# A change to a kernel

A Trainium2 kernel in raw Bass. Each change is traced through the code before it is run; then its result is given, and at the end why.

## The inputs

From the reference program:

~~~python
kernel_name = 'mk_sandwich_d1_jaxref_r8_ff4c01'
_drawn_inputs = setup_inputs
def setup_inputs(seed: int=0):
    np.random.seed(seed)
    _w = jnp.asarray
    def _L0_attn_setup():
        import jax, jax.numpy as jnp
        import numpy as np
        B, S, EMB = (2, 256, 512)
        NHEADS, KVHEADS, HEAD_D = (32, 8, 128)
        SPLITS = (NHEADS * HEAD_D, KVHEADS * HEAD_D, KVHEADS * HEAD_D)
        key = jax.random.key(seed)
        k1, k2, k3 = jax.random.split(key, 3)
        q = jax.random.normal(k1, (B, S, EMB), dtype=jnp.float32)
        w_qkv = jax.random.normal(k2, (sum(SPLITS), EMB), dtype=jnp.float32) * 0.02
        w_dense = jax.random.normal(k3, (EMB, NHEADS * HEAD_D), dtype=jnp.float32) * 0.02
        return {'q': q, 'w_qkv': w_qkv, 'w_dense': w_dense}
    _L0_attn_in = _L0_attn_setup()
    def _L0_ffn_setup():
        import jax, jax.numpy as jnp
        import numpy as np
        BS = 128
        FP8_MAX = 448.0
        def act_quant(x):
            T, K = x.shape
            xb = x.reshape(T, K // BS, BS)
            amax = jnp.max(jnp.abs(xb), axis=-1)
            scale = amax / FP8_MAX + 1e-12
            xq = (xb / scale[:, :, None]).reshape(T, K)
            return (xq, scale)
        def linear_dsv3(x, wq, w_scale):
            T, K = x.shape
            N = wq.shape[0]
            xq, xs = act_quant(x)
            xdq = (xq.reshape(T, K // BS, BS) * xs[:, :, None]).reshape(T, K)
            wdq = (wq.reshape(N // BS, BS, K // BS, BS) * w_scale[:, None, :, None]).reshape(N, K)
            return xdq @ wdq.T
        key = jax.random.key(seed)
        ks = jax.random.split(key, 4)
        DIM, INTER = (512, 1792)
        def make_qweight(k, n, m):
            w = jax.random.normal(k, (n, m), dtype=jnp.float32) * 0.02
            wb = w.reshape(n // BS, BS, m // BS, BS)
            amax = jnp.max(jnp.abs(wb), axis=(1, 3))
            scale = amax / FP8_MAX + 1e-12
            wq = (wb / scale[:, None, :, None]).reshape(n, m)
            return (wq, scale)
        x = jax.random.normal(ks[0], (2, 128, DIM), dtype=jnp.float32)
        w1, w1_scale = make_qweight(ks[1], INTER, DIM)
        w3, w3_scale = make_qweight(ks[2], INTER, DIM)
        w2, w2_scale = make_qweight(ks[3], DIM, INTER)
        return {'x': x, 'w1': w1, 'w1_scale': w1_scale, 'w3': w3, 'w3_scale': w3_scale, 'w2': w2, 'w2_scale': w2_scale}
    _L0_ffn_in = _L0_ffn_setup()
    _d = {'L0_attn_q': _L0_attn_in['q'], 'L0_attn_w_qkv': _L0_attn_in['w_qkv'], 'L0_attn_w_dense': _L0_attn_in['w_dense'], 'L0_ffn_w1': _L0_ffn_in['w1'], 'L0_ffn_w1_scale': _L0_ffn_in['w1_scale'], 'L0_ffn_w3': _L0_ffn_in['w3'], 'L0_ffn_w3_scale': _L0_ffn_in['w3_scale'], 'L0_ffn_w2': _L0_ffn_in['w2'], 'L0_ffn_w2_scale': _L0_ffn_in['w2_scale']}
    _x0 = _d['L0_attn_q']
    _d['L0_attn_q'] = jax.random.normal(jax.random.fold_in(jax.random.key(seed), 1), (1, 1024, 512), dtype=_x0.dtype)
    del _x0
    return _d
def setup_inputs(seed=0):
    import zlib
    import numpy as np
    out = dict(_drawn_inputs(seed))
    spreads = {}
    factors = {}
    for name, (base, spread) in spreads.items():
        noise = np.random.default_rng([zlib.crc32(name.encode()), seed]).standard_normal(out[name].shape)
        drawn = base * np.exp(spread * noise) if base else spread * noise
        out[name] = jnp.asarray(drawn.astype(out[name].dtype))
    for name, factor in factors.items():
        out[name] = (out[name] * factor).astype(out[name].dtype)
    return out
~~~

## The kernel

This version passes the check below. Parts that the changes do not touch are left out, as marked.

~~~python
from contextlib import ExitStack
import concourse.bass as bass
from concourse import mybir
F32 = mybir.dt.float32
F32R = mybir.dt.float32r
ALU = mybir.AluOpType
ACT = mybir.ActivationFunctionType
AXX = mybir.AxisListType.X
P = 128
BANK = 512
NEG = -1.0e38
EPS = 1e-5
FP8_MAX = 448.0
SCALE_FLOOR = 1e-12
def sandwich_kernel(nc, x, w_attn, w_dense, w_up, w_down, s_up, s_down, out):
    S, D = x.shape
    G = w_attn.shape[0]
    KT = D // P
    WC = w_attn.shape[3]
    HG = WC // P - 2
    NT = S // P
    NH = S // BANK
    C = w_up.shape[0]
    CW = w_up.shape[3] // 2
    CB = CW // P
    SCALE = float(P) ** -0.5
    K_COL, V_COL = HG * P, (HG + 1) * P
# ... lines 28 to 53 stand in the diff
        def sem(name):
            return ctx.enter_context(nc.semaphore(name))
        xnT_hi = sb("xnT_hi", [P, KT, S], F32R)
        xnT_lo_at = nc.sbuf_base
        xnT = [xnT_hi, sb("xnT_lo", [P, KT, S], F32R)]
        w = [sb(f"w_{p}", [P, KT, WC], F32R) for p in ("hi", "lo")]
        qT = [sb(f"qT_{p}", [P, HG, S], F32R) for p in ("hi", "lo")]
        kT = [sb(f"kT_{p}", [P, S], F32R) for p in ("hi", "lo")]
        v = [sb(f"v_{p}", [P, NT, P], F32R) for p in ("hi", "lo")]
        wd = [sb(f"wd_{p}", [P, HG, D], F32R) for p in ("hi", "lo")]
        pT = [sb(f"pT_{p}", [P, NT, BANK], F32R) for p in ("hi", "lo")]
        oT = [sb(f"oT_{p}", [P, BANK], F32R) for p in ("hi", "lo")]
        probs = sb("probs", [P, HG, S])
        vt = sb("vt", [P, BANK])
        xt = probs[:].rearrange("p h (u d) -> p (h u) d", d=D)
# ... lines 69 to 71 left out
        ident = sb("ident", [P, P])
# ... lines 73 to 75 left out
        lsum = sb("lsum", [P, HG])
        rsum = sb("rsum", [P, HG])
        st = sb("st", [P, NT, 6])
        mv = sb("mv", [P, NT, 2])
        mv1 = sb("mv1", [P, NT, 2])
        rstd = sb("rstd", [P, NT])
        rstd1 = sb("rstd1", [P, NT])
        half = sb("half", [P, 1])
# ... lines 84 to 90 left out
        xn1T = [xnT_hi[:], pT[1][:].rearrange("p j c -> p (j c)").rearrange("p (k s) -> p k s", k=KT)]
# ... lines 92 to 94 left out
        raw_w = raw[:].rearrange("p (k c) -> p k c", k=KT)
        raw_wd = raw[:, 0:HG * D].rearrange("p (h d) -> p h d", h=HG)
        UPC = KT * 2 * CW
        raw_up = raw[:, 0:UPC].rearrange("p (k c) -> p k c", k=KT)
        raw_down = raw[:, UPC:UPC + CB * D].rearrange("p (k d) -> p k d", k=CB)
        psS = ctx.enter_context(nc.psum_tensor("psS", [P, 2, S], F32))
        psT = ctx.enter_context(nc.psum_tensor("psT", [P, 2, BANK], F32))
        psOY = ctx.enter_context(nc.psum_tensor("psOY", [P, 2, BANK], F32))
# ... lines 103 to 108 stand in the diff
        out_done = sem("out_done")
        raw_free = sem("raw_free")
        const_ready = sem("const_ready")
# ... lines 112 to 114 left out
        w_ready = sem("w_ready")
        wd_ready = sem("wd_ready")
        stat_x, stat_y, stat_x1, stat_fin = (sem(f"stat_{n}") for n in ("x", "y", "x1", "fin"))
        rstd_x, rstd_y, rstd_x1, rstd_fin = (sem(f"rstd_{n}") for n in ("x", "y", "x1", "fin"))
        own_step = sem("own_step")
        xn_ready = sem("xn_ready")
        xn1_ready = sem("xn1_ready")
        t_full = sem("t_full")
        t_hi = sem("t_hi")
        t_done = sem("t_done")
        s_full = sem("s_full")
        s_done = sem("s_done")
        e_done = sem("e_done")
        r_done = sem("r_done")
        p_ready = sem("p_ready")
        o_full = sem("o_full")
        o_hi = sem("o_hi")
        o_done = sem("o_done")
        y_full = sem("y_full")
# ... lines 134 to 147 left out
        d_done = sem("d_done")
        z_ready = sem("z_ready")
        fin_ready = sem("fin_ready")
# ... lines 151 to 170 stand in the diff
            sp.dma_start(raw_wd, w_dense[0]).then_inc(wd_in, 16)
            with sp.Fori(0, G - 1) as g:
                sp.wait_ge(raw_free, 2 * g + 2)
                sp.dma_start(raw_w, w_attn[g + 1]).then_inc(w_in, 16)
                sp.wait_ge(raw_free, 2 * g + 3)
                sp.dma_start(raw_wd, w_dense[g + 1]).then_inc(wd_in, 16)
            sp.wait_ge(raw_free, 2 * G)
            sp.dma_start(raw_up, w_up[0]).then_inc(ffn_in, 16)
            sp.dma_start(raw_down, w_down[0]).then_inc(ffn_in, 16)
            sp.wait_ge(t_full, T_LAST)
# ... lines 181 to 191 left out
        def _(pool):
            STEP_GROUP = KT + HG
            STEP_FFN = G * STEP_GROUP
            PIECES = KT + CB
            def inverse_root(rs, means, i, stat, done):
                pool.wait_ge(stat, i + 1)
                nc.gpsimd.tensor_tensor(rs[:, i:i + 1], means[:, i, 1:2], half[:], ALU.pow).then_inc(done, 1)
            def split(parts, source, step, done):
                wait_apart()
                nc.gpsimd.tensor_scalar(parts[0], source, 1.0, 1.0, ALU.mult, ALU.mult).then_inc(pool_step, 1)
                pool.wait_ge(pool_step, step)
# ... lines 203 to 210 stand in the diff
                                        ALU.mult, ALU.mult).then_inc(p_ready, 1)
            def split_projections(g, k):
                split([t[:, k, :] for t in w], raw_w[:, k, :], g * STEP_GROUP + k + 1, w_ready)
                if k == KT - 1:
                    pool.wait_ge(w_ready, g * KT + KT)
                    pool.sem_inc(raw_free, 1)
            def split_dense(g):
                pool.wait_ge(wd_in, 16 * g + 16)
                for h in range(HG):
                    split([t[:, h, :] for t in wd], raw_wd[:, h, :], g * STEP_GROUP + KT + h + 1, wd_ready)
                pool.wait_ge(wd_ready, g * HG + HG)
                pool.sem_inc(raw_free, 1)
            def prepare(c, slot, k):
                if k < KT:
                    source, parts = raw_up[:, k, :], [t[:, k, 0:2 * CW] for t in (w, qT)[slot]]
                    table, at, n, done = s_up_b, c * (KT * 2 * CB) + k * 2 * CB, 2 * CB, up_ready
                else:
                    source, parts = raw_down[:, k - KT, :], [t[:, slot * CB + k - KT, :] for t in wd]
                    table, at, n, done = s_down_b, c * (CB * D // P) + (k - KT) * (D // P), D // P, down_ready
                blocks = source.rearrange("p (n c) -> p n c", c=P)
                scales = table[:, bass.ds(at, n)].unsqueeze(2).broadcast_to([P, n, P])
                step = STEP_FFN + c * (2 * PIECES) + 2 * k
                nc.gpsimd.tensor_tensor(blocks, blocks, scales, ALU.mult).then_inc(pool_step, 1)
                pool.wait_ge(pool_step, step + 1)
                split(parts, source, step + 2, done)
                if k == PIECES - 1:
                    pool.wait_ge(up_ready, c * KT + KT)
                    pool.wait_ge(down_ready, c * CB + CB)
                    pool.sem_inc(raw_free, 1)
# ... lines 240 to 268 left out
            nc.gpsimd.memset(half[:], -0.5).then_inc(const_ready, 1)
            nc.gpsimd.memset(ident[:], 0.0).then_inc(const_ready, 1)
            nc.gpsimd.memset(mask[:], 0.0).then_inc(const_ready, 1)
            pool.wait_ge(const_ready, 3)
            nc.gpsimd.affine_select(out=ident[:], in_=ident[:], compare_op=ALU.not_equal, fill=1.0, base=0,
                                    pattern=[[-1, P]], channel_multiplier=1).then_inc(const_ready, 1)
            nc.gpsimd.affine_select(out=mask[:, S - P:S], in_=mask[:, S - P:S], compare_op=ALU.is_ge, fill=NEG,
                                    base=0, pattern=[[-1, P]], channel_multiplier=1).then_inc(const_ready, 1)
            nc.gpsimd.memset(y[:], 0.0).then_inc(const_ready, 1)
# ... lines 278 to 332 stand in the diff
                        pool.wait_ge(ffn_in, 64)
                    if n <= PIECES:
                        prepare(1, 1, n - 1)
# ... lines 336 to 339 left out
            feed_forward_chunk(C - 1, 0, False)
            for s in range(NT - 2, NT + 1):
# ... lines 342 to 399 stand in the diff
                    hi_of_hidden(n - 2, n % 2)
            with act.Fori(0, (C - 1) // 2) as r:
# ... lines 402 to 407 left out
        def _(dve):
            own = [0]
            def link(instruction):
                own[0] += 1
                instruction.then_inc(own_step, 1)
# ... lines 413 to 490 stand in the diff
            def residual(s):
                i = ORDER[s]
                dve.wait_ge(rstd_y, s + 1)
                link(normalise(y[:, i, :], y[:, i, :], mv, rstd, s))
                dve.wait_ge(x_in[i], 32)
                link(nc.vector.tensor_tensor(x1[:, i, :], x1[:, i, :], y[:, i, :], ALU.add))
                statistics(x1[:, i, :], s, mv1, stat_x1)
            def scaled_norm(s):
                i, slot = ORDER[s], s % 2
                dve.wait_ge(rstd_x1, s + 1)
                link(normalise(y[:, i, :], x1[:, i, :], mv1, rstd1, s))
                link(block_max(y[:, i, :], amax[:, slot, :]))
                link(block_scale(qs[:, slot, :], amax[:, slot, :]))
                nc.vector.reciprocal(qr[:, slot, :], qs[:, slot, :]).then_inc(scaled, 1)
# ... lines 505 to 519 left out
            def lo_of_hidden(n, slot):
                dve.wait_ge(ht_hi, n + 1)
                lo_part(hT[1][:, slot, :], psS[:, slot, BANK:BANK + CW], hT[0][:, slot, :]).then_inc(ht_done, 1)
            def add_down(n, s, first):
                dve.wait_ge(d_full, n + 1)
                tile, bank = y[:, ORDER[s], :], psOY[:, s % 2, :]
                if first:
                    nc.vector.tensor_copy(tile, bank).then_inc(d_done, 1)
                else:
                    nc.vector.tensor_tensor(tile, bank, tile, ALU.add).then_inc(d_done, 1)
# ... lines 530 to 568 stand in the diff
                    lo_of_hidden(n - 2, n % 2)
                if n >= 3:
# ... lines 571 to 596 left out
        def _(pe):
            def product(dst, pieces, **flags):
                terms = [t for lhs, rhs in pieces for t in split_passes(lhs, rhs)]
# ... lines 600 to 633 stand in the diff
                    last = product(psS[:, h % 2, at + key:at + key + cols],
# ... lines 635 to 658 stand in the diff
                    if s == 0:
                        pe.wait_ge(wd_ready, g * HG + HG)
                terms = split_passes([t[:, h * P:(h + 1) * P] for t in oT], [t[:, h, :] for t in wd])
                for k, (a, b) in enumerate(terms):
# ... lines 663 to 702 stand in the diff
                product(psS[:, slot, 0:BANK], [([t[:, m, i * P:(i + 1) * P] for t in xn1T], [t[:, m, :] for t in up])
                                               for m in range(KT)]).then_inc(gu_full, 1)
            def turn_hidden(n, slot):
# ... lines 706 to 708 left out
                for m in range(CB):
                    last = nc.tensor.transpose(psS[:, slot, BANK + m * P:BANK + (m + 1) * P],
                                               h_sb[:, slot, m * P:(m + 1) * P], ident[:])
                last.then_inc(ht_full, 1)
            def down(n, slot, weights):
# ... lines 714 to 716 left out
                product(psOY[:, slot, :], [([t[:, slot, m * P:(m + 1) * P] for t in hT],
                                            [t[:, weights * CB + m, :] for t in wd])
# ... lines 719 to 736 stand in the diff
                        pe.wait_ge(s_done, G * NT * HG + 2)
                    pe.wait_ge(t_done, T_ATT + n)
                    gate_up(n - 1, (n - 1) % 2, ORDER[n - 1], up_place[0])
                if n >= 3:
                    if n == 3:
                        pe.wait_ge(down_ready, CB)
                        pe.wait_ge(y_done, G * NT + 1)
# ... lines 744 to 760 left out
def kernel(L0_attn_q, L0_attn_w_qkv, L0_attn_w_dense, L0_ffn_w1, L0_ffn_w1_scale, L0_ffn_w3, L0_ffn_w3_scale,
# ... lines 762 to 766 left out
    S, D = x.shape
    KT, G, HG, C = D // P, 8, 4, 7
# ... lines 769 to 772 left out
    w_attn = rows.reshape(G, (HG + 2) * P, KT, P).transpose(0, 3, 2, 1)
# ... lines 774 to 776 left out
    CW = F // C
    CB = CW // P
# ... lines 779 to 784 left out
    arrays, args = {}, []
# ... lines 786 to 793 left out
~~~

## The check

Each version is built for the chip and then run in the instruction-level simulator with its race detector on. The run must end, and the outputs must be finite and agree with the reference within bounds. A version can fail by a data race, a semaphore race, a deadlock, NaN or inf, wrong values, a read of memory that it has not written, or a refusal by the build. The simulator fills memory that was never written with NaN and refuses most reads of bytes that still belong to an earlier tile.

## Change 1, to the kernel above

~~~diff
--- before.py
+++ after.py
@@ -28,26 +28,80 @@
     TPB = BANK // P
     assert D == BANK and HG == TPB and HG * P == D and C % 2 == 1 and 2 * CW == BANK and NH == 2
     ORDER = [t for a in range(NT // 2) for t in (a, NT - 1 - a)]
-    PROJECTIONS = [("K", 0), ("VT", 0), ("Q", 0, 0), ("V", 0), ("Y",), ("Q", 0, 1), ("Q", 0, 2), ("Q", 0, 3),
-                   ("K", 1), ("VT", 1), ("Q", 1, 0), ("S", 0), ("S", 1), ("V", 1), ("S", 2), ("S", 3),
-                   ("E", 0), ("E", 1), ("Q", 1, 1), ("E", 2), ("E", 3), ("Q", 1, 2), ("Q", 1, 3)]
-    T_PRO = NT
-    T_OF = {what: k for k, what in enumerate(p for p in PROJECTIONS if p[0] not in "SEY")}
-    VT_USES = [T_OF["VT", half] for half in range(NH)]
     def p_banks(s):
         return (ORDER[s] + TPB) // TPB
-    T_P = [len(T_OF)]
-    for s in range(NT):
-        T_P.append(T_P[-1] + HG * p_banks(s))
-    T_GROUP = T_P[NT]
-    T_ATT = T_PRO + G * T_GROUP
-    H_GROUP = T_GROUP - NH
-    T_LAST = T_PRO + (G - 1) * T_GROUP + T_P[0]
-    assert T_PRO % 2 == 0 and T_GROUP % 2 == 0
-    def hi_count(k):
-        return k + 1 - sum(k > u for u in VT_USES)
-    def p_use(s, h, b):
-        return T_P[s] + b * HG + h
+    def step_items(s, last):
+        items, following, two = [], s < NT - 1, p_banks(s) == 2
+        shares = [[], [0], [1], [2, 3]] if following else [[], [], [0, 1], [2, 3]]
+        for h in range(HG):
+            items.append(("P", s, 0, h))
+            if following:
+                items.append(("S", s + 1, h))
+            elif h == 1 and not last:
+                items.append(("K", 0))
+            if following and h >= 1:
+                items.append(("E", s + 1, h - 1))
+            if s >= 1:
+                items += [("Y", s - 1, head) for head in shares[h]]
+            if last and h == 1 and s >= 2:
+                items.append(("NB", s - 2))
+            if last and h == 2 and s >= 3:
+                items.append(("NC", s - 3))
+        if not following and not last:
+            items.append(("Q", 0, 0))
+        if two:
+            for h in range(HG):
+                items.append(("P", s, 1, h))
+                if following and h == 0:
+                    items.append(("E", s + 1, HG - 1))
+                items.append(("PV", s, h))
+        items += [("PV", s, j) for j in range(HG if two else 0, ORDER[s] + 1)]
+        if s >= 1:
+            items.append(("A", s - 1))
+            if last:
+                items.append(("NA", s - 1))
+        items.append(("O", s))
+        if following and not two:
+            items.append(("E", s + 1, HG - 1))
+        if 1 <= s <= KT:
+            items.append(("W", s - 1))
+        return items
+    ENDING = [("K", 1), ("S", 0, 0), ("VT", 1), ("S", 0, 1), ("Q", 1, 0), ("V", 1), ("S", 0, 2), ("S", 0, 3),
+              ("E", 0, 0), ("E", 0, 1), ("Q", 1, 1), ("E", 0, 2), ("E", 0, 3), ("Q", 1, 2), ("Q", 1, 3)]
+    PROLOGUE = [*(("X", i) for i in range(TPB)), ("K", 0), ("X", 4), ("Q", 0, 0), ("X", 5), ("VT", 0), ("X", 6),
+                ("Q", 0, 1), ("X", 7), ("V", 0), ("Q", 0, 2), ("Q", 0, 3)] + ENDING
+    GROUP = ([item for s in range(NT) for item in step_items(s, False)]
+             + [("VT", 0), ("Q", 0, 1), ("V", 0), *(("Y", NT - 1, h) for h in range(HG)), ("D",), ("Q", 0, 2),
+                ("Q", 0, 3), ("A", NT - 1)] + ENDING)
+    LAST_GROUP = [item for s in range(NT) for item in step_items(s, True)]
+    def turns(items):
+        return [item for item in items if item[0] in ("X", "K", "Q", "VT", "V", "P")]
+    def copies(items):
+        return [item for item in turns(items) if item[0] != "VT"]
+    class Part:
+        def __init__(self, items, g, uses, hi_copies):
+            self.items, self.g, self.uses, self.hi_copies = items, g, uses, hi_copies
+            self.first = items is PROLOGUE
+            self.turn = {item: k for k, item in enumerate(turns(items))}
+            self.copy = {item: k for k, item in enumerate(copies(items))}
+        def bank(self, item):
+            return self.turn[item] % 2
+        def use(self, item):
+            return self.uses + self.turn[item]
+        def hi(self, item):
+            return self.hi_copies + self.copy[item] + 1
+    T_PRO, T_GROUP = len(turns(PROLOGUE)), len(turns(GROUP))
+    H_PRO, H_GROUP = len(copies(PROLOGUE)), len(copies(GROUP))
+    T_LAST = T_PRO + (G - 1) * T_GROUP
+    T_ATT = T_LAST + len(turns(LAST_GROUP))
+    H_ATT = H_PRO + (G - 1) * H_GROUP + len(copies(LAST_GROUP))
+    assert T_PRO % 2 == 0 and T_GROUP % 2 == 0 and T_ATT % 2 == 0
+    def prologue():
+        return Part(PROLOGUE, -1, 0, 0)
+    def group(g):
+        return Part(GROUP, g, T_GROUP * g + T_PRO, H_GROUP * g + H_PRO)
+    def last_group():
+        return Part(LAST_GROUP, G - 1, T_LAST, H_PRO + (G - 1) * H_GROUP)
     with ExitStack() as ctx:
         def sb(name, shape, dt=F32):
             return ctx.enter_context(nc.sbuf_tensor(name, shape, dt))
@@ -103,6 +157,7 @@
         psO, psY = psOY[:, 0, :], psOY[:, 1, :]
         x_in = [sem(f"x_in{i}") for i in range(NT)]
         scales_in = sem("scales_in")
+        w0_in = [sem(f"w0_in{k}") for k in range(KT)]
         w_in = sem("w_in")
         wd_in = sem("wd_in")
         ffn_in = sem("ffn_in")
@@ -151,20 +206,37 @@
         block = ctx.enter_context(nc.Block())
         def score_offset(i):
             return P if (i + 1) * P > BANK and (i + 1) * P % BANK == P else 0
-        def banks_of(s):
-            return [(b, h) for b in range(p_banks(s)) for h in range(HG)]
-        def p_piece(t, s, h, b):
-            return t[:, b * TPB:min((b + 1) * TPB, ORDER[s] + 1), h * P:(h + 1) * P]
+        def softmax_count(part, s, h):
+            return (part.g + (1 if s == 0 else 0)) * (NT * HG) + s * HG + h + 1
+        def behind(item):
+            back = {len(turns(p)) - 1 - turns(p).index(item) for p in (PROLOGUE, GROUP)}
+            assert len(back) == 1
+            return back.pop()
+        def tile_of(t, i):
+            return t[:, :, i * P:(i + 1) * P]
+        def free_size(ap):
+            return ap.shape[1] * (ap.shape[2] if len(ap.shape) == 3 else 1)
+        def turned(item):
+            kind, *a = item
+            if kind == "X":
+                return [tile_of(t, a[0]) for t in xnT]
+            if kind == "K":
+                return [t[:, a[0] * BANK:(a[0] + 1) * BANK] for t in kT]
+            if kind == "Q":
+                return [t[:, a[1], a[0] * BANK:(a[0] + 1) * BANK] for t in qT]
+            if kind == "V":
+                return [t[:, a[0] * TPB:(a[0] + 1) * TPB, :] for t in v]
+            s, b, h = a
+            return [t[:, b * TPB:min((b + 1) * TPB, ORDER[s] + 1), h * P:(h + 1) * P] for t in pT]
         def split_passes(a, b):
             (a_hi, a_lo), (b_hi, b_lo) = a, b
             return [(a_hi, b_hi), (a_hi, b_lo), (a_lo, b_hi)]
         @block.sync
         def _(sp):
-            sp.dma_start(xt[:, 0, :], x[0:P, :]).then_inc(x_in[0], 16)
-            sp.dma_start(xt[:, 1, :], x[P:2 * P, :]).then_inc(x_in[1], 16)
-            sp.dma_start(raw_w, w_attn[0]).then_inc(w_in, 16)
-            for i in range(2, NT):
+            for i in range(NT):
                 sp.dma_start(xt[:, i, :], x[i * P:(i + 1) * P, :]).then_inc(x_in[i], 16)
+                if i < KT:
+                    sp.dma_start(raw_w[:, i, :], w_attn[0][:, i, :]).then_inc(w0_in[i], 16)
             for table, source in ((s_up_b, s_up), (s_down_b, s_down)):
                 sp.dma_start(table[:], source.broadcast_to([P, source.shape[1]])).then_inc(scales_in, 16)
             sp.wait_ge(raw_free, 1)
@@ -203,8 +275,8 @@
                 nc.gpsimd.tensor_tensor(parts[1], source, parts[0].bitcast(F32), ALU.subtract).then_inc(done, 1)
             def wait_apart():
                 pool.sem_inc(pool_passed, 1)
-            def norm_head(g, s, h):
-                pool.wait_ge(r_done, g * (NT * HG) + s * HG + h + 1)
+            def norm_head(part, s, h):
+                pool.wait_ge(r_done, softmax_count(part, s, h))
                 wait_apart()
                 cols = (ORDER[s] + 1) * P
                 nc.gpsimd.tensor_scalar(probs[:, h, 0:cols], probs[:, h, 0:cols], rsum[:, h:h + 1], 1.0,
@@ -278,55 +350,53 @@
             for i in range(NT):
                 inverse_root(rstd, mv, i, stat_x, rstd_x)
                 if i < KT:
-                    if i == 0:
-                        pool.wait_ge(w_in, 16)
+                    pool.wait_ge(w0_in[i], 16)
                     split_projections(0, i)
             split_dense(0)
             for h in range(HG):
-                norm_head(0, 0, h)
+                norm_head(prologue(), 0, h)
             with pool.Fori(0, G - 1) as g:
-                for s in range(NT - 1):
-                    for h in range(HG):
-                        norm_head(g, s + 1, h)
-                    if s == 1:
-                        pool.wait_ge(w_in, 16 * g + 32)
-                        pool.wait_ge(t_full, T_PRO + g * T_GROUP + T_P[0])
-                    if 1 <= s <= KT:
-                        split_projections(g + 1, s - 1)
-                pool.wait_ge(y_full, g * NT + NT)
-                split_dense(g + 1)
-                for h in range(HG):
-                    norm_head(g + 1, 0, h)
+                part = group(g)
+                for kind, *args in part.items:
+                    if kind == "E":
+                        norm_head(part, *args)
+                    elif kind == "W":
+                        if args == [0]:
+                            pool.wait_ge(w_in, 16 * g + 16)
+                            pool.wait_ge(t_full, part.uses)
+                        split_projections(g + 1, *args)
+                    elif kind == "D":
+                        pool.wait_ge(y_full, g * NT + NT)
+                        split_dense(g + 1)
             def residual_roots(s):
                 inverse_root(rstd1, mv1, s, stat_x1, rstd_x1)
             def quantise_tile(s):
                 pool.wait_ge(scaled, s + 1)
                 quantise(y[:, ORDER[s], :], qs[:, s % 2, :], qr[:, s % 2, :], xn1_ready)
-            for s in range(NT):
-                for h in range(HG):
-                    if s < NT - 1:
-                        norm_head(G - 1, s + 1, h)
-                    if h == 1 and s >= 2:
-                        residual_roots(s - 2)
-                    if h == 2 and s >= 3:
-                        quantise_tile(s - 3)
-                if s >= 1:
-                    inverse_root(rstd, mv, s - 1, stat_y, rstd_y)
-                if s == 1:
-                    pool.wait_ge(scales_in, 32)
-                    pool.wait_ge(ffn_in, 32)
-                    pool.wait_ge(t_full, T_LAST)
-                if 1 <= s <= KT:
-                    prepare(0, 0, s - 1)
+            part = last_group()
+            for kind, *args in part.items:
+                if kind == "E":
+                    norm_head(part, *args)
+                elif kind == "W":
+                    if args == [0]:
+                        pool.wait_ge(scales_in, 32)
+                        pool.wait_ge(ffn_in, 32)
+                        pool.wait_ge(t_full, T_LAST)
+                    prepare(0, 0, *args)
+                elif kind == "NA":
+                    inverse_root(rstd, mv, *args, stat_y, rstd_y)
+                elif kind == "NB":
+                    residual_roots(*args)
+                elif kind == "NC":
+                    quantise_tile(*args)
             inverse_root(rstd, mv, NT - 1, stat_y, rstd_y)
             for n in range(NT + 1):
                 if n < 2:
                     residual_roots(NT - 2 + n)
                 if n < 3:
                     quantise_tile(NT - 3 + n)
-                if n == 0:
-                    for k in range(KT, PIECES):
-                        prepare(0, 0, k)
+                if n < CB:
+                    prepare(0, 0, KT + n)
                 if n >= 1:
                     quantise_hidden(n - 1, (n - 1) % 2)
                     if n == 1:
@@ -342,58 +412,40 @@
                 finish(s)
         @block.scalar
         def _(act):
-            def hi_of_turn(dst, g, k):
-                act.wait_ge(t_full, g * T_GROUP + T_PRO + k + 1)
-                src = psT[:, k % 2, :]
-                if dst.shape[1:] != src.shape[1:]:
-                    src = psT[:, k % 2, 0:dst.shape[1] * P].rearrange("p (a b) -> p a b", b=P)
+            def hi_of_turn(dst, bank, count):
+                act.wait_ge(t_full, count)
+                src = psT[:, bank, 0:free_size(dst)]
+                if len(dst.shape) == 3:
+                    src = src.rearrange("p (a b) -> p a b", b=P)
                 nc.scalar.copy(dst, src).then_inc(t_hi, 1)
-            def exponentials(g, s, h):
-                act.wait_ge(s_done, g * (NT * HG) + 2 + s * HG + h + 1)
+            def exponentials(part, s, h):
+                act.wait_ge(s_done, 2 + softmax_count(part, s, h))
                 row = probs[:, h, 0:(ORDER[s] + 1) * P]
                 nc.scalar.activation(row, row, ACT.Exp, bias=negmax[:, h:h + 1], scale=-1.0,
                                      accum_out=lsum[:, h:h + 1]).then_inc(e_done, 1)
-            def projections(g):
-                for what in PROJECTIONS:
-                    kind, args = what[0], what[1:]
-                    if kind == "K":
-                        hi_of_turn(kT[0][:, args[0] * BANK:(args[0] + 1) * BANK], g, T_OF[what])
-                    elif kind == "Q":
-                        hi_of_turn(qT[0][:, args[1], args[0] * BANK:(args[0] + 1) * BANK], g, T_OF[what])
-                    elif kind == "V":
-                        hi_of_turn(v[0][:, args[0] * TPB:(args[0] + 1) * TPB, :], g, T_OF[what])
+            def attention(part):
+                for item in part.items:
+                    kind, *args = item
+                    if item in part.copy:
+                        hi_of_turn(turned(item)[0], part.bank(item), part.use(item) + 1)
                     elif kind == "E":
-                        exponentials(g, 0, args[0])
-            def steps(g):
-                for s in range(NT):
-                    for b, h in banks_of(s):
-                        hi_of_turn(p_piece(pT[0], s, h, b), g, p_use(s, h, b))
-                        if s < NT - 1 and b == 0 and h >= 1:
-                            exponentials(g, s + 1, h - 1)
-                        if s < NT - 1 and (b, h) == (0, HG - 1):
-                            exponentials(g, s + 1, HG - 1)
-                    act.wait_ge(o_full, g * NT + s + 1)
-                    nc.scalar.copy(oT[0][:], psO).then_inc(o_hi, 1)
-            def hi_of_xn(dst, i, slot, count):
-                act.wait_ge(t_full, count)
-                nc.scalar.copy(dst[:, :, i * P:(i + 1) * P],
-                               psT[:, slot, :].rearrange("p (a b) -> p a b", b=P)).then_inc(t_hi, 1)
+                        exponentials(part, *args)
+                    elif kind == "O":
+                        act.wait_ge(o_full, part.g * NT + args[0] + 1)
+                        nc.scalar.copy(oT[0][:], psO).then_inc(o_hi, 1)
             def silu_gate(n, slot):
                 act.wait_ge(gu_full, n + 1)
                 nc.scalar.activation(g_sb[:, slot, :], psS[:, slot, 0:CW], ACT.Silu).then_inc(g_done, 1)
             def hi_of_hidden(n, slot):
                 act.wait_ge(ht_full, n + 1)
                 nc.scalar.copy(hT[0][:, slot, :], psS[:, slot, BANK:BANK + CW]).then_inc(ht_hi, 1)
-            for i in range(NT):
-                hi_of_xn(xnT[0], i, i % 2, i + 1)
-            projections(0)
+            attention(prologue())
             with act.Fori(0, G - 1) as g:
-                steps(g)
-                projections(g + 1)
-            steps(G - 1)
+                attention(group(g))
+            attention(last_group())
             for n in range(NT + 1):
                 if n < NT:
-                    hi_of_xn(xn1T[0], ORDER[n], n % 2, T_ATT + n + 1)
+                    hi_of_turn(tile_of(xn1T[0], ORDER[n]), n % 2, T_ATT + n + 1)
                 if n >= 1:
                     silu_gate(n - 1, (n - 1) % 2)
                 if n >= 2:
@@ -413,78 +465,67 @@
                 dve.wait_ge(own_step, own[0])
             def lo_part(dst, psum, hi):
                 return nc.vector.tensor_tensor(dst, psum, hi.bitcast(F32), ALU.subtract)
-            def lo_of_turn(parts, g, k):
-                dst = parts[1]
-                dve.wait_ge(t_hi, g * H_GROUP + T_PRO + hi_count(k))
-                src = psT[:, k % 2, :]
-                if dst.shape[1:] != src.shape[1:]:
-                    src = psT[:, k % 2, 0:dst.shape[1] * P].rearrange("p (a b) -> p a b", b=P)
-                lo_part(dst, src, parts[0]).then_inc(t_done, 1)
-            def copy_vt(g, half):
-                k = T_OF["VT", half]
-                dve.wait_ge(t_full, g * T_GROUP + T_PRO + k + 1)
-                nc.vector.tensor_copy(vt[:], psT[:, k % 2, :]).then_inc(t_done, 1)
-            def masked_max(g, s, h):
-                dve.wait_ge(s_full, g * (NT * HG) + s * HG + h + 1)
+            def lo_of_turn(parts, bank, count):
+                dve.wait_ge(t_hi, count)
+                src = psT[:, bank, 0:free_size(parts[1])]
+                if len(parts[1].shape) == 3:
+                    src = src.rearrange("p (a b) -> p a b", b=P)
+                lo_part(parts[1], src, parts[0]).then_inc(t_done, 1)
+            def masked_max(part, s, h):
+                dve.wait_ge(s_full, softmax_count(part, s, h))
                 dve.sem_inc(dve_passed, 1)
                 cols, at = (ORDER[s] + 1) * P, score_offset(ORDER[s])
                 nc.vector.tensor_tensor_reduce(out=probs[:, h, 0:cols], in0=psS[:, h % 2, at:at + cols],
                                                in1=mask[:, S - cols:S], scale=-SCALE, scalar=-NEG,
                                                op0=ALU.add, op1=ALU.min,
                                                accum_out=negmax[:, h:h + 1]).then_inc(s_done, 1)
-            def invert_sum(g, s, h):
-                dve.wait_ge(e_done, g * (NT * HG) + s * HG + h + 1)
-                nc.vector.reciprocal(rsum[:, h:h + 1], lsum[:, h:h + 1]).then_inc(r_done, 1)
-            def add_projection(g, s):
-                dve.wait_ge(y_full, g * NT + s + 1)
+            def add_projection(part, s):
+                dve.wait_ge(y_full, part.g * NT + s + 1)
                 tile = y[:, ORDER[s], :]
                 nc.vector.tensor_tensor(tile, psY, tile, ALU.add).then_inc(y_done, 1)
-            def projections(g, finish_group=False):
-                for what in PROJECTIONS:
-                    kind, args = what[0], what[1:]
-                    if kind == "Y" and finish_group:
-                        add_projection(g - 1, NT - 1)
-                    if kind == "K":
-                        lo_of_turn([t[:, args[0] * BANK:(args[0] + 1) * BANK] for t in kT], g, T_OF[what])
-                    elif kind == "Q":
-                        lo_of_turn([t[:, args[1], args[0] * BANK:(args[0] + 1) * BANK] for t in qT], g, T_OF[what])
-                    elif kind == "V":
-                        lo_of_turn([t[:, args[0] * TPB:(args[0] + 1) * TPB, :] for t in v], g, T_OF[what])
-                    elif kind == "VT":
-                        copy_vt(g, args[0])
+            def attention(part):
+                for item in part.items:
+                    kind, *args = item
+                    if kind == "X":
+                        i = args[0]
+                        if i + 1 < NT:
+                            normalise_x(i + 1)
+                        if i + 2 < NT:
+                            x_statistics(i + 2)
+                    if kind == "VT":
+                        dve.wait_ge(t_full, part.use(item) + 1)
+                        nc.vector.tensor_copy(vt[:], psT[:, part.bank(item), :]).then_inc(t_done, 1)
+                    elif item in part.copy:
+                        lo_of_turn(turned(item), part.bank(item), part.hi(item))
                     elif kind == "S":
-                        masked_max(g, 0, args[0])
+                        masked_max(part, *args)
                     elif kind == "E":
-                        invert_sum(g, 0, args[0])
-            def steps(g, between=None):
-                for s in range(NT):
-                    for b, h in banks_of(s):
-                        lo_of_turn([p_piece(t, s, h, b) for t in pT], g, p_use(s, h, b))
-                        if s < NT - 1 and b == 0:
-                            masked_max(g, s + 1, h)
-                            if h >= 1:
-                                invert_sum(g, s + 1, h - 1)
-                        if s < NT - 1 and (b, h) == (p_banks(s) - 1, 0 if b else HG - 1):
-                            invert_sum(g, s + 1, HG - 1)
-                        if between and b == 0:
-                            between(s, h)
-                    if s >= 1:
-                        add_projection(g, s - 1)
-                        if between:
-                            between(s, HG)
-                    dve.wait_ge(o_hi, g * NT + s + 1)
-                    lo_part(oT[1][:], psO, oT[0][:]).then_inc(o_done, 1)
+                        dve.wait_ge(e_done, softmax_count(part, *args))
+                        h = args[1]
+                        nc.vector.reciprocal(rsum[:, h:h + 1], lsum[:, h:h + 1]).then_inc(r_done, 1)
+                    elif kind == "A":
+                        add_projection(part, *args)
+                    elif kind == "O":
+                        dve.wait_ge(o_hi, part.g * NT + args[0] + 1)
+                        lo_part(oT[1][:], psO, oT[0][:]).then_inc(o_done, 1)
+                    elif kind == "NA":
+                        output_statistics(*args)
+                    elif kind == "NB":
+                        residual(*args)
+                    elif kind == "NC":
+                        scaled_norm(*args)
             def statistics(src, s, means, done):
                 link(nc.vector.bn_stats(st[:, s, :], src))
                 link(nc.vector.bn_aggr(means[:, s, :], st[:, s, :]))
                 nc.vector.tensor_scalar(means[:, s, 1:2], means[:, s, 1:2], EPS, None, ALU.add).then_inc(done, 1)
             def normalise(dst, src, means, rs, s):
                 return nc.vector.tensor_scalar(dst, src, means[:, s, 0:1], rs[:, s:s + 1], ALU.subtract, ALU.mult)
-            def lo_of_xn(parts, i, slot, count):
-                dve.wait_ge(t_hi, count)
-                cols = slice(i * P, (i + 1) * P)
-                lo_part(parts[1][:, :, cols], psT[:, slot, :].rearrange("p (a b) -> p a b", b=P),
-                        parts[0][:, :, cols]).then_inc(t_done, 1)
+            def x_statistics(i):
+                dve.wait_ge(x_in[i], 16)
+                statistics(xt[:, i, :], i, mv, stat_x)
+            def normalise_x(i):
+                dve.wait_ge(rstd_x, i + 1)
+                normalise(xt[:, i, :], xt[:, i, :], mv, rstd, i).then_inc(xn_ready, 1)
             def output_statistics(s):
                 dve.wait_ge(y_done, (G - 1) * NT + s + 2)
                 statistics(y[:, ORDER[s], :], s, mv, stat_y)
@@ -530,39 +571,25 @@
             dve.sem_inc(s_done, 2)
             dve.sem_inc(o_done, 1)
             dve.sem_inc(y_done, 1)
-            for i in range(NT + 2):
-                if i < NT:
-                    dve.wait_ge(x_in[i], 16)
-                    statistics(xt[:, i, :], i, mv, stat_x)
-                if 1 <= i <= NT:
-                    dve.wait_ge(rstd_x, i)
-                    normalise(xt[:, i - 1, :], xt[:, i - 1, :], mv, rstd, i - 1).then_inc(xn_ready, 1)
-                if i >= 2:
-                    lo_of_xn(xnT, i - 2, i % 2, i - 1)
+            x_statistics(0)
+            x_statistics(1)
+            normalise_x(0)
             dve.wait_ge(const_ready, 6)
-            projections(0)
+            attention(prologue())
             with dve.Fori(0, G - 1) as g:
-                steps(g)
-                projections(g + 1, finish_group=True)
-            def norms(s, h):
-                if h == 1 and s >= 2:
-                    residual(s - 2)
-                if h == 2 and s >= 3:
-                    scaled_norm(s - 3)
-                if h == HG:
-                    output_statistics(s - 1)
-            steps(G - 1, norms)
-            add_projection(G - 1, NT - 1)
+                attention(group(g))
+            attention(last_group())
+            add_projection(last_group(), NT - 1)
             output_statistics(NT - 1)
             for n in range(NT + 1):
+                if n < NT:
+                    lo_of_turn([tile_of(t, ORDER[n]) for t in xn1T], n % 2, H_ATT + n + 1)
+                    if n >= NT - 2:
+                        link(nc.vector.memset(y[:, ORDER[n], :], 0.0))
                 if n < 2:
                     residual(NT - 2 + n)
                 if n < 3:
                     scaled_norm(NT - 3 + n)
-                if n < NT:
-                    lo_of_xn(xn1T, ORDER[n], n % 2, T_PRO + G * H_GROUP + n + 1)
-                    if n >= NT - 2:
-                        link(nc.vector.memset(y[:, ORDER[n], :], 0.0))
                 if n >= 1:
                     make_hidden(n - 1, (n - 1) % 2)
                 if n >= 2:
@@ -600,34 +627,38 @@
                 for k, (a, b) in enumerate(terms):
                     last = nc.tensor.matmul(dst, a, b, start=(k == 0), stop=(k == len(terms) - 1))
                 return last
-            def turn_ring(g, k):
-                pe.wait_ge(t_done, g * T_GROUP + T_PRO + k - 1)
-                return psT[:, k % 2, :]
-            def project(g, k, col, half):
-                bank = turn_ring(g, k)
-                product(bank, [([t[:, m, col:col + P] for t in w],
-                                [t[:, m, half * BANK:(half + 1) * BANK] for t in xnT])
-                               for m in range(KT)]).then_inc(t_full, 1)
-            def turn_tile(src, i, ready, count, uses):
+            def turn_bank(part, item):
+                if not part.first or part.turn[item] >= 2:
+                    pe.wait_ge(t_done, part.use(item) - 1)
+                return psT[:, part.bank(item), :]
+            def project(part, item, col, half, first=False):
+                bank = turn_bank(part, item)
+                for m in range(KT):
+                    if first:
+                        pe.wait_ge(w_ready, (part.g + 1) * KT + m + 1)
+                    terms = split_passes([t[:, m, col:col + P] for t in w],
+                                         [t[:, m, half * BANK:(half + 1) * BANK] for t in xnT])
+                    for k, (a, b) in enumerate(terms):
+                        last = nc.tensor.matmul(bank, a, b, start=(m == 0 and k == 0), stop=(m == KT - 1 and k == 2))
+                last.then_inc(t_full, 1)
+            def turn_tile(bank, src, ready, count):
                 pe.wait_ge(ready, count)
-                if uses + i >= 2:
-                    pe.wait_ge(t_done, uses + i - 1)
                 for m in range(KT):
-                    last = nc.tensor.transpose(psT[:, i % 2, m * P:(m + 1) * P], src[:, m * P:(m + 1) * P], ident[:])
+                    last = nc.tensor.transpose(bank[:, m * P:(m + 1) * P], src[:, m * P:(m + 1) * P], ident[:])
                 last.then_inc(t_full, 1)
-            def turn_values(g, b):
-                pe.wait_ge(t_done, g * T_GROUP + T_PRO + T_OF["VT", b] + 1)
-                bank = turn_ring(g, T_OF["V", b])
+            def turn_values(part, item):
+                bank = turn_bank(part, item)
+                pe.wait_ge(t_done, part.use(("VT", item[1])) + 1)
                 for m in range(TPB):
                     last = nc.tensor.transpose(bank[:, m * P:(m + 1) * P], vt[:, m * P:(m + 1) * P], ident[:])
                 last.then_inc(t_full, 1)
-            def scores(g, s, h):
+            def scores(part, s, h):
                 i = ORDER[s]
                 if s == 0 and h == 0:
-                    pe.wait_ge(t_done, g * T_GROUP + T_PRO + T_OF["Q", 0, HG - 1] + 1)
-                if s == 1 and h == 0:
-                    pe.wait_ge(t_done, g * T_GROUP + T_PRO + T_P[0])
-                pe.wait_ge(s_done, g * (NT * HG) + s * HG + h + 1)
+                    pe.wait_ge(t_done, part.use(("Q", 0, HG - 1)) + 1)
+                if s == 1:
+                    pe.wait_ge(t_done, part.uses - behind(("Q", 1, h)))
+                pe.wait_ge(s_done, softmax_count(part, s, h))
                 at, key = score_offset(i), 0
                 while key < (i + 1) * P:
                     cols = max(2 * P, min(BANK - (at + key) % BANK, (i + 1) * P - key))
@@ -635,24 +666,26 @@
                                    [([t[:, h, i * P:(i + 1) * P] for t in qT], [t[:, key:key + cols] for t in kT])])
                     key += cols
                 last.then_inc(s_full, 1)
-            def turn_probs(g, s, h, b):
+            def turn_probs(part, item):
+                _, s, b, h = item
+                bank = turn_bank(part, item)
                 if b == 0:
-                    pe.wait_ge(p_ready, g * (NT * HG) + s * HG + h + 1)
-                bank = turn_ring(g, p_use(s, h, b))
+                    pe.wait_ge(p_ready, softmax_count(part, s, h))
                 for j in range(b * TPB, min((b + 1) * TPB, ORDER[s] + 1)):
                     last = nc.tensor.transpose(bank[:, (j % TPB) * P:(j % TPB + 1) * P],
                                                probs[:, h, j * P:(j + 1) * P], ident[:])
                 last.then_inc(t_full, 1)
-            def weighted_values(g, s, j):
+            def weighted_values(part, s, j):
                 if j == 0:
-                    pe.wait_ge(o_done, g * NT + s + 1)
+                    pe.wait_ge(o_done, part.g * NT + s + 1)
                 if j % TPB == 0:
-                    pe.wait_ge(t_done, g * T_GROUP + T_PRO + p_use(s, HG - 1, j // TPB) + 1)
+                    pe.wait_ge(t_done, part.use(("P", s, j // TPB, HG - 1)) + 1)
                 for k, (a, b) in enumerate(split_passes([t[:, j, :] for t in v], [t[:, j, :] for t in pT])):
                     last = nc.tensor.matmul(psO, a, b, start=(j == 0 and k == 0), stop=(j == ORDER[s] and k == 2))
                 if j == ORDER[s]:
                     last.then_inc(o_full, 1)
-            def output_share(g, s, h):
+            def output_share(part, s, h):
+                g = part.g
                 if h == 0:
                     pe.wait_ge(o_done, g * NT + s + 2)
                     pe.wait_ge(y_done, g * NT + s + 1)
@@ -663,40 +696,29 @@
                     last = nc.tensor.matmul(psY, a, b, start=(h == 0 and k == 0), stop=(h == HG - 1 and k == 2))
                 if h == HG - 1:
                     last.then_inc(y_full, 1)
-            def projections(g, finish_group=False):
-                pe.wait_ge(w_ready, KT * g + KT)
-                pe.wait_ge(t_done, NT // 2)
-                for what in PROJECTIONS:
-                    kind, args = what[0], what[1:]
-                    if kind == "Y" and finish_group:
-                        for h in range(HG):
-                            output_share(g - 1, NT - 1, h)
-                    if what == ("K", 1):
-                        pe.wait_ge(t_done, NT)
-                    if kind == "K":
-                        project(g, T_OF[what], K_COL, args[0])
+            def attention(part):
+                for item in part.items:
+                    kind, *args = item
+                    if kind == "X":
+                        turn_tile(turn_bank(part, item), xt[:, args[0], :], xn_ready, args[0] + 1)
+                    elif kind == "K":
+                        if part.first:
+                            pe.wait_ge(t_done, part.use(("X", (args[0] + 1) * TPB - 1)) + 1)
+                        project(part, item, K_COL, args[0], first=(args[0] == 0))
                     elif kind == "VT":
-                        project(g, T_OF[what], V_COL, args[0])
+                        project(part, item, V_COL, args[0])
                     elif kind == "Q":
-                        project(g, T_OF[what], args[1] * P, args[0])
+                        project(part, item, args[1] * P, args[0])
                     elif kind == "V":
-                        turn_values(g, args[0])
+                        turn_values(part, item)
                     elif kind == "S":
-                        scores(g, 0, args[0])
-            def steps(g):
-                shares, last_shares = [[], [0], [1], [2, 3]], [[], [], [0, 1], [2, 3]]
-                for s in range(NT):
-                    for b, h in banks_of(s):
-                        turn_probs(g, s, h, b)
-                        if b == 0:
-                            if s < NT - 1:
-                                scores(g, s + 1, h)
-                            for head in (shares if s < NT - 1 else last_shares)[h] if s >= 1 else []:
-                                output_share(g, s - 1, head)
-                        else:
-                            weighted_values(g, s, h)
-                    for j in range(HG if p_banks(s) > 1 else 0, ORDER[s] + 1):
-                        weighted_values(g, s, j)
+                        scores(part, *args)
+                    elif kind == "P":
+                        turn_probs(part, item)
+                    elif kind == "PV":
+                        weighted_values(part, *args)
+                    elif kind == "Y":
+                        output_share(part, *args)
             def gate_up(n, slot, i, up):
                 if not isinstance(n, int) or n >= 2:
                     pe.wait_ge(h_made, n - 1)
@@ -719,18 +741,16 @@
                                            for m in range(CB)]).then_inc(d_full, 1)
             up_place = [[t[:, :, 0:2 * CW] for t in w], [t[:, :, 0:2 * CW] for t in qT]]
             pe.wait_ge(const_ready, 4)
-            for i in range(NT):
-                turn_tile(xt[:, i, :], i, xn_ready, i + 1, 0)
-            projections(0)
+            attention(prologue())
             with pe.Fori(0, G - 1) as g:
-                steps(g)
-                projections(g + 1, finish_group=True)
-            steps(G - 1)
+                attention(group(g))
+            attention(last_group())
             for h in range(HG):
-                output_share(G - 1, NT - 1, h)
+                output_share(last_group(), NT - 1, h)
             for n in range(NT + 1):
                 if n < NT:
-                    turn_tile(y[:, ORDER[n], :], n, xn1_ready, n + 1, T_ATT)
+                    pe.wait_ge(t_done, T_ATT + n - 1)
+                    turn_tile(psT[:, n % 2, :], y[:, ORDER[n], :], xn1_ready, n + 1)
                 if n >= 1:
                     if n == 1:
                         pe.wait_ge(up_ready, KT)
~~~

### Trace

1. Hunks in order.
- Head: `PROJECTIONS`, `T_P`, `hi_count` become item lists (`PROLOGUE`, `GROUP`, `LAST_GROUP`) and `Part`; the expressions behind the `t_full`/`t_done`/`t_hi` counts change.
- Semaphores: four `w0_in`.
- Helpers: `softmax_count`, `behind`, `turned`, `free_size`. SP loads `w_attn[0]` in four pieces.
- Pool: item walk; `prepare(0, 0, KT + n)` spread over n = 0, 1.
- ACT and DVE: item walks over `psT`, `probs`, `oT`, `y`; x statistics interleaved with the X items.
- DVE tail: `lo_of_turn` and memset before `residual`.
- PE: X turns mixed with projections, next group's K0/Q00 inside step 7, per-m waits on `w_ready`.

2. Constants. S=1024, NT=8, HG=KT=TPB=4, CW=256, CB=2. `ORDER` = 0,7,1,6,2,5,3,4; `p_banks` = 1,2,1,2,1,2,1,2, so 48 P turns. The 14 projection turns are K 2, VT 2, V 2, Q 8. `T_PRO` = 8+14 = 22, `T_GROUP` = 62, `T_LAST` = 22+434 = 456, `T_ATT` = 504: all even. Copies: 20, 60, 48; `H_ATT` = 20+420+48 = 488. Each turn item is unique within its list, so the dictionaries lose nothing. Asserts hold.

3. Ring of `psT`. Turn index k waits `part.use(item) - 1`, that is, index k-2 finished by DVE. The prologue skips this only for indices 0 and 1. DVE increments `t_done` in item order for both VT and copies; ACT increments `t_hi` only for items in `part.copy`, and DVE waits `hi_copies + copy + 1`. In group 0 the first P waits `t_done` ≥ 21 on bank 0, index 22. Index 20 is then read. Counts agree, and ACT and DVE never hold one bank together, since the lo part waits for the hi copy.

4. Prologue, could it lock? DVE: stats 0, stats 1, normalise 0; X0 does normalise 1, stats 2; X3 does normalise 4, stats 5. Pool: root i waits `stat_x` i+1, then `w0_in[i]`, then the split. Normalise 4 needs root 4, which needs stats 4, done at X2, and splits 0..3, which need DMA only. At X4 normalise 5 needs root 5, stats 5 from X3. X6 normalises tile 7, whose statistics came at X5. The DMAs for x and `w0` carry no waits. K0 waits `t_done` ≥ 4, after X0..X3 wrote columns 0:512. K1 (index 15) waits for X7 at index 11, so `t_done` ≥ 12. No cycle and no early read.

5. `xt` lies over `probs`. `masked_max(0, 0)` writes `probs[:, 0, 0:128]`. It waits `s_full`, incremented by a matmul after X7 in PE order; the Trainium skill's tensor page says matmuls complete in program order. Closed.

6. `w_ready` per slice. `project(..., first=True)` waits `(part.g + 1) * KT + m + 1`: 1..4 in the prologue, 4g+5.. in a group. The increment sits on the lo subtract, after the hi wait on `pool_step`. Group g writes w through W items in steps 1..4 after `t_full` ≥ `part.uses`, so all readers of the old w ended. K0 sits in step 7. The accumulation in the bank starts only at m=0,k=0 and nothing else writes that bank meanwhile. The first weights now use `w0_in`; hence `w_in` reaches 16g+16 for the load of group g+1, matching `pool.wait_ge(w_in, 16 * g + 16)`.

7. Early K0 and Q00 inside step 7: does any reader of `kT` half 0 or `qT[:, 0, 0:512]` remain? Scores for s=7 were issued in step 6, since step 7 has no `following`. ACT writes after K0's `t_full`, which follows those matmuls. `v` is rewritten only after V0's turn, behind all PV(7, j). `vt` is rewritten by VT1 after V0's transposes. Closed.

8. Scores waits. S(0,0) waits `use(("Q", 0, 3)) + 1`, covering K0 and all Q half 0; its 256 key columns stay in half 0. S(1,h) waits `part.uses - behind(("Q", 1, h))`; behind is 4, 2, 1, 0 for h = 0..3 (V1, Q11, Q12, Q13 follow Q10). K1 is earlier in the ring, so it is covered. Both lists share `ENDING`, so the assert in `behind` holds.

9. Softmax counts. `softmax_count` for s=0 gives (g+1)·32+h+1 with g=-1 in the prologue: 1..4. For s ≥ 1 it gives 32g+4s+h+1, continuous with the former. `s_done` starts at 2, so score n waits for the mask of n-2, same `psS` half. `probs` for s+1 may overwrite while P(s,1,h) is unread when s is odd; then `ORDER[s+1]` is 1, 2 or 3, at most 512 columns, and P(s,1,h) reads from 512 on. `rsum` is rewritten only after scores that follow the transpose which waited `p_ready`.

10. Moved E(s+1, 3). In two-bank steps ACT now copies P(s,1,0) first. That turn needs P(s,0,2) finished, independent of E. In one-bank steps ACT reaches E after O; `o_full` does not need E(s+1,3). PE asks for p_ready(s+1,3) in step s+1. In the one-bank steps of the last group Pool meets NA(s-1) before E; NA needs DVE's A and NA, which precede its E too. No cycle.

11. Output. PV(s,0) waits `o_done` s+1 with start value 1; Y(s,0) waits `o_done` s+2 and `y_done` s+1. `oT` is rewritten after `o_full(s)`, later than all Y(s-1) in PE order. Y(7) of group g keeps `part.g` = g, needing `y_done` 8g+8, met by A(6) in step 7. Pool's D waits `y_full` 8g+8 before writing `wd`. A(7) after Q03 precedes the next group's Y(0), which needs 8g+9.

12. Last group and tail. NB(s-2) waits for NA from step s-1; NC(s-3) waits for NB from step s-1. At n=0 DVE first waits for turn 0, needing only `xn1_ready` 1, made at step 3. Five tiles are quantised before the tail, and n=0,1,2 supply 5,6,7; PE uses tile 5 at n=5. The lo write into `pT[1]` follows turns issued after every PV. The memsets at n=6,7 are far from residual at n=0,1. Is `wd` free when `prepare(0, 0, 4)` runs? `residual_roots(6)` just before waits on DVE work after `add_projection` of tile 7, which waited the final `y_full`. `prepare(0, 0, 5)` at n=1 keeps `pool_step` order and releases `raw` before `wait_ge(ffn_in, 64)`. PE needs `down_ready` 2 only at n=3.

13. Are operands legal? `free_size` gives 512 for K, Q, V, X and 128·n for P; three-dimensional destinations get the rearranged view. `w_attn[0][:, i, :]` is [128, 768], as is `raw_w[:, i, :]`. `T_GROUP * g` uses the same integer-times-register form as the earlier `KT * g`. SBUF is unchanged.

14. The bodies of `quantise` and `quantise_hidden` are left out; earlier interleaving with `prepare`, whose step numbers leave no room for them, supports the moved order. The riskiest new access is K0's per-slice read of `w` in step 7, closed by `pe.wait_ge(w_ready, (part.g + 1) * KT + m + 1)` and the Pool wait on `t_full` before W0. No fault was found; the forecast is a pass.

Verdict before the run: it passes the check (chance of passing: 90 in 100).

### Result

The version deadlocked.

~~~text
DeadlockException: Deadlock detected!
simulate(): machine quiescent with 9 timeline(s) still parked — deadlock:
  Core 0: PL waits for DVE, DVE waits for ACT, ACT waits for PE, PE waits for PL.
  The program has branches, so an instruction said to be still to come may never run.
  Core 0: PL is stuck at I-237 (EventSemaphore, just before kernel.py:282): r_done (Sem141) is 4 and must be >= 5. DVE I-2189 (Reciprocal, kernel.py:505) would add 1, but comes 11 instructions after I-2171, where DVE is stuck; 59 more instructions would add to it.
  Core 0: DVE is stuck at I-2171 (TensorTensor, kernel.py:467): t_hi (Sem136) is 20 and must be >= 21. ACT I-1297 (TensorCopy, kernel.py:420) would add 1, but ACT is stuck at it; 115 more instructions would add to it.
  Core 0: ACT is stuck at I-1297 (TensorCopy, kernel.py:420): t_full (Sem135) is 22 and must be >= 23. PE I-4130 (Matmult, kernel.py:675) would add 1, but PE is stuck at it; 117 more instructions would add to it.
  Core 0: PE is stuck at I-4130 (Matmult, kernel.py:675): p_ready (Sem142) is 4 and must be >= 33. PL I-238 (TensorScalarPtr, kernel.py:282) would add 1, but comes 1 instruction after I-237, where PL is stuck; 59 more instructions would add to it.
  Core 0: SP is stuck at I-6536 (FusedRegOps, just before kernel.py:248): raw_free (
~~~

## Trying a fix

PE waits for `p_ready` 33 while it is 4; ACT wants `t_full` 23, DVE `t_hi` 21, Pool `r_done` 5, each behind that turn. The SP line is cut. The prologue's four E(0,h) items raise `p_ready` to 4, with `part.g` = -1. `turn_probs` for P(0,0,0) of group 0 now waits `softmax_count(part, 0, 0)` = (0+1)*32+1 = 33. That helper gives s=0 the next group's number, right for S and E, which stand in `ENDING` one part early, but P(0,...) stands in its own group; the old count was 1. The change set this off by using one helper for both. The repair restores g*32+s*4+h+1 in `turn_probs`. Changing the helper would break S(0) and E(0). Its other printed calls serve only S or E.

~~~diff
--- before.py
+++ after.py
@@ -671,5 +671,5 @@
                 bank = turn_bank(part, item)
                 if b == 0:
-                    pe.wait_ge(p_ready, softmax_count(part, s, h))
+                    pe.wait_ge(p_ready, part.g * (NT * HG) + s * HG + h + 1)
                 for j in range(b * TPB, min((b + 1) * TPB, ORDER[s] + 1)):
                     last = nc.tensor.transpose(bank[:, (j % TPB) * P:(j % TPB + 1) * P],
~~~

Group 0 now waits for 1 to 4, which the prologue supplies, and group g for 32g+1 to 32g+4, supplied by the previous part's `ENDING`. Counts for s of 1 and above stay as they were, and register arithmetic keeps the earlier form. The risk is a second fault: the run never got past the first P turn, so early K0, the moved E items and the tail are untested. Recounting their waits found no cycle, so a pass is likely. Chance of passing: 87 in 100.

The patched version passed the check.

The run confirms the cure: every P turn of step 0 now passes, and the check ends with values in bounds. Early K0, the moved E items and the reordered tail, which the first run never reached, passed in this one run together; none was tested alone. The patched version was not run on a chip. The patch gives up no overlap and keeps the rest of the change. The code shows no other place to mend.

## Why change 1 failed

The rule that decides is semaphore arithmetic in the code: a wait for at least a count must be reachable by increments that do not themselves depend on that wait. Before the change, `turn_probs` computed its threshold from its own group's `g`, and the step 0 calls of the next group's softmax passed `g + 1` explicitly, so the two could not be confused. A chip would hang too (not run): the wait cannot be satisfied, and the Trainium skill's page "Debugging Trainium Hangs" names unsatisfiable semaphore waits as a cause of kernel hangs.

The trace in hindsight. Step 9 went wrong. It found that `softmax_count` gives (g+1)·32+h+1 for s = 0 and called the series continuous, but checked it only for the producers and the scores. It never substituted the value into the wait of `turn_probs`. The removed line `pe.wait_ge(p_ready, g * (NT * HG) + s * HG + h + 1)` stands in the diff beside its replacement, and evaluating both for the first P of group 0 shows the fault.

Step 3 took that P as far as `t_done` ≥ 21 and left out its second wait. Step 10 declared no cycle after looking at p_ready(s+1, 3) only for later steps; the ring closes at step 0. The finding of no fault in step 14 falls with these.

To carry over. When one helper replaces several semaphore thresholds in a software-pipelined loop, evaluate it at every call for the step computed a group ahead, and compare producers and consumers separately with the removed formula.
